# A change to a kernel

A Trainium2 kernel in Tile for eight cores. Each change is traced through the code before it is run; then its result is given, and at the end why.

## The reference

~~~python
import numpy as np
import jax
import jax.numpy as jnp
def _softmax(x, axis=-1):
    return jax.nn.softmax(x, axis=axis)
def _gelu(x):
    return jax.nn.gelu(x, approximate=True)
def _silu(x):
    return jax.nn.silu(x)
def _sigmoid(x):
    return jax.nn.sigmoid(x)
def _layernorm(x, axis=-1, eps=1e-05):
    m = jnp.mean(x, axis=axis, keepdims=True)
    v = jnp.var(x, axis=axis, keepdims=True)
    return (x - m) / jnp.sqrt(v + eps)
def _scatter_add(tgt, idx, src, axis=0):
    return tgt.at[idx].add(src)
def _segment_sum(src, seg, n):
    return jax.ops.segment_sum(src, seg, n)
kernel_name = 'mk_seq_postln_d1_jaxref_r8_bfee4a'
def setup_float32(seed: int=0):
    np.random.seed(seed)
    _w = jnp.asarray
    def _L0_attn_setup():
        import jax, jax.numpy as jnp
        import numpy as np
        B, L, D, H = (2, 256, 128, 16)
        C = D // H
        SCALE = 1.0 / np.sqrt(D).astype(np.float32)
        key = jax.random.key(0)
        ks = jax.random.split(key, 5)
        return {'x': jax.random.normal(ks[0], (B, L, D), dtype=jnp.float32), 'w_qkv': jax.random.normal(ks[1], (3 * D, D), dtype=jnp.float32) * (1.0 / np.sqrt(D)), 'b_qkv': jax.random.normal(ks[2], (3 * D,), dtype=jnp.float32) * 0.02, 'w_o': jax.random.normal(ks[3], (D, D), dtype=jnp.float32) * (1.0 / np.sqrt(D)), 'b_o': jax.random.normal(ks[4], (D,), dtype=jnp.float32) * 0.02}
    _L0_attn_in = _L0_attn_setup()
    def _L0_ffn_setup():
        import jax, jax.numpy as jnp
        import numpy as np
        NUM_EXPERTS = 8
        N_EMBD = 128
        D_FF = 4 * N_EMBD
        B, S = (4, 256)
        key = jax.random.key(0)
        ks = jax.random.split(key, 6)
        x = jax.random.normal(ks[0], (B, S, N_EMBD), dtype=jnp.float32)
        gate_w = jax.random.normal(ks[1], (N_EMBD, NUM_EXPERTS), dtype=jnp.float32) * 0.02
        w1 = jax.random.normal(ks[2], (NUM_EXPERTS, N_EMBD, D_FF), dtype=jnp.float32) * 0.02
        b1 = jnp.zeros((NUM_EXPERTS, D_FF), dtype=jnp.float32)
        w2 = jax.random.normal(ks[3], (NUM_EXPERTS, D_FF, N_EMBD), dtype=jnp.float32) * 0.02
        b2 = jnp.zeros((NUM_EXPERTS, N_EMBD), dtype=jnp.float32)
        return {'x': x, 'gate_w': gate_w, 'w1': w1, 'b1': b1, 'w2': w2, 'b2': b2}
    _L0_ffn_in = _L0_ffn_setup()
    _d = {'L0_attn_x': _L0_attn_in['x'], 'L0_attn_w_qkv': _L0_attn_in['w_qkv'], 'L0_attn_b_qkv': _L0_attn_in['b_qkv'], 'L0_attn_w_o': _L0_attn_in['w_o'], 'L0_attn_b_o': _L0_attn_in['b_o'], 'L0_ffn_gate_w': _L0_ffn_in['gate_w'], 'L0_ffn_w1': _L0_ffn_in['w1'], 'L0_ffn_b1': _L0_ffn_in['b1'], 'L0_ffn_w2': _L0_ffn_in['w2'], 'L0_ffn_b2': _L0_ffn_in['b2']}
    _x0 = _d['L0_attn_x']
    _d['L0_attn_x'] = jax.random.normal(jax.random.fold_in(jax.random.key(0), 1), (8, 512, 128), dtype=_x0.dtype)
    del _x0
    return _d
def reference_float32(L0_attn_x, L0_attn_w_qkv, L0_attn_b_qkv, L0_attn_w_o, L0_attn_b_o, L0_ffn_gate_w, L0_ffn_w1, L0_ffn_b1, L0_ffn_w2, L0_ffn_b2):
    def _L0_attn_ref(x, w_qkv, b_qkv, w_o, b_o):
        import jax, jax.numpy as jnp
        import numpy as np
        B, L, D, H = (2, 256, 128, 16)
        C = D // H
        SCALE = 1.0 / np.sqrt(D).astype(np.float32)
        b, l, d = x.shape
        h, c = (H, d // H)
        qkv = jnp.einsum('bld,ed->ble', x, w_qkv) + b_qkv
        q, k, v = jnp.split(qkv, 3, axis=-1)
        q = q.reshape(b, l, h, c)
        k = k.reshape(b, l, h, c)
        v = v.reshape(b, l, h, c)
        attn = jax.nn.softmax(jnp.einsum('blhc,bmhc->bhlm', q, k) * SCALE, axis=-1)
        heads = jnp.einsum('bhlm,bmhc->blhc', attn, v).reshape(b, l, d)
        return jnp.einsum('bld,ed->ble', heads, w_o) + b_o + x
    def _L0_ffn_ref(x, gate_w, w1, b1, w2, b2):
        import jax, jax.numpy as jnp
        import numpy as np
        NUM_EXPERTS = 8
        N_EMBD = 128
        D_FF = 4 * N_EMBD
        B, S = (4, 256)
        Bb, Ss, D = x.shape
        x_flat = x.reshape(-1, D)
        router_logits = x_flat @ gate_w
        router_probs = jax.nn.softmax(router_logits, axis=-1)
        expert_idx = jnp.argmax(router_probs, axis=-1)
        expert_w = jnp.take_along_axis(router_probs, expert_idx[:, None], axis=1)[:, 0]
        out = jnp.zeros_like(x_flat)
        for e in range(NUM_EXPERTS):
            h = jax.nn.gelu(x_flat @ w1[e] + b1[e], approximate=False)
            y = h @ w2[e] + b2[e]
            sel = expert_idx == e
            out = out + jnp.where(sel, expert_w, 0.0)[:, None] * y
        return out.reshape(Bb, Ss, D)
    x = L0_attn_x
    x = _layernorm(x + _L0_attn_ref(x, L0_attn_w_qkv, L0_attn_b_qkv, L0_attn_w_o, L0_attn_b_o), axis=-1)
    x = _layernorm(x + _L0_ffn_ref(x, L0_ffn_gate_w, L0_ffn_w1, L0_ffn_b1, L0_ffn_w2, L0_ffn_b2), axis=-1)
    return x
_drawn_inputs = setup_float32
def setup_float32(seed=0):
    import zlib
    import numpy as np
    out = dict(_drawn_inputs(seed))
    spreads = {'L0_ffn_b1': (0.0, 0.8), 'L0_ffn_b2': (0.0, 0.477)}
    factors = {'L0_attn_b_qkv': 4.89,
     'L0_attn_b_o': 5.421,
     'L0_ffn_gate_w': 3.068,
     'L0_ffn_w1': 6.179,
     'L0_ffn_w2': 5.617}
    for name, (base, spread) in spreads.items():
        noise = np.random.default_rng([zlib.crc32(name.encode()), seed]).standard_normal(out[name].shape)
        drawn = base * np.exp(spread * noise) if base else spread * noise
        out[name] = jnp.asarray(drawn.astype(out[name].dtype))
    for name, factor in factors.items():
        out[name] = (out[name] * factor).astype(out[name].dtype)
    return out
def setup_inputs():
    return {k: jnp.asarray(v).astype(jnp.bfloat16) for k, v in setup_float32(0).items()}
def reference(**inputs):
    out = reference_float32(**{k: v.astype(jnp.float32) for k, v in inputs.items()})
    return jax.tree.map(lambda v: v.astype(jnp.bfloat16), out)
~~~

## The kernel

This version passes the check below. Parts that the changes do not touch are left out, as marked.

~~~python
import numpy as np
import concourse.bass as bass
import concourse.tile as tile
from concourse import mybir
from concourse.libnrt import get_dma_mask_from_physical, PhysicalAddress, ArmIdentity
BF = mybir.dt.bfloat16
F16 = mybir.dt.float16
F32 = mybir.dt.float32
I32 = mybir.dt.int32
U32 = mybir.dt.uint32
AF = mybir.ActivationFunctionType
OP = mybir.AluOpType
AX = mybir.AxisListType
ET = mybir.EngineType
# ... lines 15 to 17 left out
NS = 3
# ... lines 19 to 21 left out
def phys_of(arm, logical):
    for k in range(128):
        a = ArmIdentity(arm.node_id_4 * 128 + k, n=512 if arm.node_id_4 else 128)
        if a.logical == logical:
            return k
    raise AssertionError
def kernel(tc, ins, outs):
# ... lines 29 to 31 left out
    wqkv, bqkv = ins["L0_attn_w_qkv"], ins["L0_attn_b_qkv"]
    wo, bo = ins["L0_attn_w_o"], ins["L0_attn_b_o"]
    gw, w1, b1, w2, b2 = (ins["L0_ffn_" + k] for k in ("gate_w", "w1", "b1", "w2", "b2"))
    ar = np.arange(128)
    cf = np.zeros((128, 3 * 128 + 4 + 8 + 8), np.float32)
    cf[:, 0:128] = np.eye(128)
    cf[:, 128:256] = ar[:, None] < ar[None, :]
    cf[:, 256:384] = (ar[:, None] // 8) == (ar[None, :] // 8)
    for i in range(4):
        cf[:, 384 + i] = ((ar // 8) % 4 == i)
    for e in range(8):
        cf[:, 388 + e] = ar + CAP * e
        cf[0, 396 + e] = CAP * e
    cf_d = nc.inline_tensor(cf, name="constf")
    from contextlib import ExitStack
    with ExitStack() as st:
        P1 = st.enter_context(tc.tile_pool(name="p1", bufs=1))
        PW = st.enter_context(tc.tile_pool(name="pw", bufs=3))
        PP = st.enter_context(tc.tile_pool(name="pp", bufs=8))
        psS = st.enter_context(tc.tile_pool(name="psS", bufs=2, space=bass.MemoryType.PSUM))
        psN = st.enter_context(tc.tile_pool(name="psN", bufs=1, space=bass.MemoryType.PSUM))
        psM = st.enter_context(tc.tile_pool(name="psM", bufs=3, space=bass.MemoryType.PSUM))
        nc.scalar.preload_act_table_set("natural_log_exp_and_others")
        def T(shape, dt, name):
            return P1.tile(shape, dt, name=name)
        x_sb = T([128, 4, 128], BF, "x_sb")
        nc.sync.dma_start(out=x_sb[:], in_=x[0].rearrange("(p t) d -> p t d", p=128))
        wq_sb = T([128, 3, 128], BF, "wq_sb")
        nc.scalar.dma_start(out=wq_sb[:], in_=wqkv[:, :].rearrange("(t p) d -> p t d", p=128))
        bq_sb = T([128, 3], BF, "bq_sb")
        nc.sync.dma_start(out=bq_sb[:], in_=bqkv[:].rearrange("(t p) -> p t", p=128))
        cst = T([128, 404], F32, "cst")
        nc.sync.dma_start(out=cst[:], in_=cf_d[:, :])
        wo_sb = T([128, 128], BF, "wo_sb")
        nc.sync.dma_start(out=wo_sb[:], in_=wo[:, :])
        gw_sb = T([128, 8], BF, "gw_sb")
        nc.sync.dma_start(out=gw_sb[:], in_=gw[:, :])
        w1_sb = T([128, 8, 512], BF, "w1_sb")
# ... lines 70 to 76 stand in the diff
        iof = T([128, 128], F32, "iof")
        idb = T([128, 128], BF, "idb")
        z32 = T([128, 512], BF, "z32")
# ... lines 80 to 86 stand in the diff
        ones16 = T([128, 128], F16, "ones16")
# ... lines 88 to 95 stand in the diff
            for n, s in enumerate(srcs):
                nc.tensor.transpose(ps[:, n * 128:(n + 1) * 128], s, idb[:])
            copy(dst, ps[:, 0:128 * len(srcs)])
        xT = T([128, 512], BF, "xT")
        wT = T([128, 384], BF, "wT")
        qT = T([128, 512], BF, "qT")
        kT = T([128, 512], BF, "kT")
        kTm = T([128, 4, 512], BF, "kTm")
        def proj(k):
            ps = psM.tile([128, 512], F32, name="ps_q", tag="m")
            nc.tensor.matmul(ps[:], lhsT=wT[:, k * 128:(k + 1) * 128], rhs=xT[:], start=True, stop=True)
            return ps
        with tc.manual_schedule(engines={ET.Activation, ET.PE, ET.DVE, ET.Pool}):
            nc.gpsimd.iota(iof[:], pattern=[[1, 128]], base=0, channel_multiplier=-1, allow_small_or_imprecise_dtypes=True)
            nc.vector.memset(z32[:], 0.0)
            nc.vector.tensor_scalar(idb[:], iof[:], 0.0, None, op0=OP.is_equal)
            warm = psS.tile([128, 2, 512], F32, name="S")
            for k in range(8):
                nc.tensor.matmul(warm[:, k % 2, :], lhsT=z32[:, 0:128], rhs=z32[:], start=True, stop=True)
            nc.gpsimd.memset(vz[:].rearrange("p a b c -> p (a b c)").bitcast(U32), 0)
            nc.gpsimd.tensor_copy(bqf[:], bq_sb[:])
            nc.vector.memset(onz[:], 0.0)
# ... lines 118 to 125 stand in the diff
            nc.vector.memset(ones16[:], 1.0)
            nc.vector.memset(onr[:], 0.0)
            nc.vector.memset(onr[0:1, :], 1.0)
            nc.vector.memset(onr[32:33, :], 1.0)
            transp(xT[:], [x_sb[:, t, :] for t in range(4)], nc.vector.tensor_copy)
            transp(wT[:, 128:256], [wq_sb[:, 1, :]], nc.scalar.copy)
            transp(wT[:, 0:128], [wq_sb[:, 0, :]], nc.scalar.copy)
            psk = proj(1)
            psq = proj(0)
            nc.vector.tensor_scalar(kTm[:, 0, :], psk[:], bqf[:, 1:2], cst[:, 384:385], op0=OP.add, op1=OP.mult)
# ... lines 136 to 146 stand in the diff
                sl = slice(mc * 128, (mc + 1) * 128)
                nc.tensor.matmul(psv[:, sl], lhsT=xT[:, sl], rhs=wT[:, 256:384], start=True, stop=True)
            for i in range(4):
                src = psv[:].rearrange("p (m j c) -> p m j c", m=4, j=4)[:, :, :, 8 * i:8 * i + 8]
                dst = vz[:, i].rearrange("p m (j c) -> p m j c", j=4)[:, :, :, 8 * i:8 * i + 8]
                nc.vector.tensor_copy(dst, src)
                if i < 3:
                    nc.vector.tensor_scalar(kTm[:, i + 1, :], kT[:], cst[:, 385 + i:386 + i], None, op0=OP.mult)
        WG = T([128, 136], BF, "WG")
        WGl = T([128, 8], BF, "WGl")
        XG = T([128, 136], BF, "XG")
        brow = T([128, 136], BF, "brow")
        csn = T([128, 8], F32, "csn")
        trib = T([128, 128], BF, "trib")
        blkb = T([128, 128], BF, "blkb")
# ... lines 162 to 178 stand in the diff
            nc.gpsimd.iota(iota8[:], pattern=[[1, 8]], base=0, channel_multiplier=0, allow_small_or_imprecise_dtypes=True)
            nc.gpsimd.iota(iosl[:], pattern=[[1, 8 * CAP]], base=0, channel_multiplier=0, allow_small_or_imprecise_dtypes=True)
# ... lines 181 to 189 stand in the diff
            nc.tensor.matmul(psg[:, 0:8], lhsT=wo_sb[:], rhs=gw_sb[:], start=True, stop=True)
            nc.tensor.matmul(psg[:, 8:16], lhsT=onesb[:], rhs=gw_sb[:], start=True, stop=True)
            nc.vector.tensor_copy(WG[:, 128:136], psg[:, 0:8])
            nc.vector.tensor_tensor(WGl[:], psg[:, 0:8], WG[:, 128:136], op=OP.subtract)
            nc.vector.tensor_scalar(csn[:], psg[:, 8:16], -1.0, None, op0=OP.mult)
        def derived_b():
            psb = psM.tile([1, 136], F32, name="ps_br", tag="m")
            kw = dict(skip_group_check=True)
            nc.tensor.matmul(psb[:, 0:128], lhsT=bo_sb[:], rhs=idb[:], start=True, stop=False, **kw)
            nc.tensor.matmul(psb[:, 128:136], lhsT=bo_sb[:], rhs=gw_sb[:], start=False, stop=False, **kw)
            nc.tensor.matmul(psb[:, 128:136], lhsT=bq_sb[:, 2:3], rhs=WGl[:], start=False, stop=False, **kw)
            nc.tensor.matmul(psb[:], lhsT=bq_sb[:, 2:3], rhs=WG[:], start=False, stop=True, **kw)
            nc.vector.tensor_copy(brow[0:1, :], psb[:])
            nc.vector.tensor_tensor(brow[32:33, :], psb[:], brow[0:1, :], op=OP.subtract)
        def guard(n):
            ps = psM.tile([128, 512], F32, name="ps_bd", tag="m")
            nc.tensor.matmul(ps[:], lhsT=blkb[:], rhs=sq[:, n, :], start=True, stop=True)
            nc.vector.tensor_reduce(mm[:, n:n + 1], ps[:], axis=AX.X, op=OP.max)
            if n == 1:
                nc.vector.tensor_tensor(bd[:], mm[:, 0:1], mm[:, 1:2], op=OP.mult)
        def guard_flag():
            db = T([128, 128], BF, "db")
            nc.vector.tensor_scalar(db[:], idb[:], bd[:], None, op0=OP.mult)
            ps2 = psM.tile([128, 128], F32, name="ps_bd2", tag="m")
            nc.tensor.matmul(ps2[:], lhsT=onesb[:], rhs=db[:], start=True, stop=True)
            bm = T([128, 1], F32, "bm")
            nc.vector.tensor_reduce(bm[:], ps2[:], axis=AX.X, op=OP.max)
# ... lines 217 to 224 stand in the diff
        headsT = T([128, 512], BF, "headsT")
        x1 = T([128, 5, 128], F32, "x1")
        x1b = T([128, 5, 128], BF, "x1b")
        pw_ = T([128, 5], F32, "pw_")
        oh = T([128, 5, 8], BF, "oh")
        yo = T([128, 4, 128], BF, "yo")
        perm = T([128, NS, 8 * CAP], BF, "perm")
        posT = T([128, NS * 128], F16, "posT")
        def qk(u):
            c, i, jp = u // 8, (u // 2) % 4, u % 2
            S = psS.tile([128, 2, 512], F32, name="S")
            for mc in range(4):
                for hh in range(2):
                    r = slice(32 * (2 * jp + hh), 32 * (2 * jp + hh) + 32)
                    nc.tensor.matmul(S[:, hh, mc * 128:(mc + 1) * 128], lhsT=kTm[r, i, mc * 128:(mc + 1) * 128],
                                     rhs=qT[r, c * 128:(c + 1) * 128], start=True, stop=True,
                                     tile_position=(32 * (2 * jp + hh), 0))
            pt = PP.tile([128, 2, 512], BF, name="pt")
            nc.scalar.activation(pt[:], S[:], AF.Exp, scale=SCALE)
# ... lines 244 to 261 stand in the diff
                    r = slice(32 * j, 32 * j + 32)
                    nc.tensor.matmul(nd[r, 0:256], lhsT=z32[:, 0:32], rhs=z32[:, 0:256], start=False, stop=True,
                                     tile_position=(0, 32 * j), **kw)
        def norm_rc(nd, fast):
            rc = PW.tile([128, 128], F32, name="rc")
            if fast:
                lg = PW.tile([128, 128], F32, name="lg")
                nc.scalar.activation(lg[:], nd[:, 128:256], AF.Ln)
                nc.scalar.activation(rc[:], lg[:], AF.Exp, scale=-1.0)
            else:
                nc.vector.reciprocal(rc[:], nd[:, 128:256])
            return rc
        def norm_mul(t, nd, rc):
            nc.vector.tensor_tensor(headsT[:, t * 128:(t + 1) * 128], nd[:, 0:128], rc[:], op=OP.mult)
        def z_mm(t, xt=None, ht=None):
            sl = slice(t * 128, (t + 1) * 128)
            xt = xT[:, sl] if xt is None else xt
            ht = headsT[:, sl] if ht is None else ht
            pz = psM.tile([128, 136], F32, name="ps_z", tag="m")
            kw = dict(skip_group_check=True)
            nc.tensor.matmul(pz[:], lhsT=xt, rhs=XG[:], start=True, stop=False, **kw)
            nc.tensor.matmul(pz[:], lhsT=onr[:], rhs=brow[:], start=False, stop=False, **kw)
# ... lines 284 to 297 stand in the diff
            L = PW.tile([128, 8], F32, name="L")
            nc.vector.scalar_tensor_tensor(L[:], csn[:], mv[:, 0:1], pz[:, 128:136], op0=OP.mult, op1=OP.add)
            mx = PW.tile([128, 8], F32, name="mx")
            nc.vector.max(mx[:], L[:])
            ix = PW.tile([128, 8], U32, name="ix")
            nc.vector.max_index(ix[:], mx[:], L[:])
            ixf = PW.tile([128, 1], F32, name="ixf")
            nc.vector.tensor_copy(ixf[:], ix[:, 0:1])
            nc.vector.tensor_scalar(oh[:, t, :], iota8[:], ixf[:], None, op0=OP.is_equal)
            return L, mx
        def x1_out(t, pz, mv, rs, which):
            dst = x1b if which == 0 else x1
            nc.vector.tensor_scalar(dst[:, t, :], pz[:, 0:128], mv[:, 0:1], rs[:], op0=OP.subtract, op1=OP.mult)
        def prob_pow(L, mx, rs):
            Ls = PW.tile([128, 8], F32, name="Ls")
            nc.vector.tensor_scalar(Ls[:], L[:], mx[:, 0:1], rs[:], op0=OP.subtract, op1=OP.mult)
            ex = PW.tile([128, 8], F32, name="ex")
            nc.gpsimd.tensor_tensor(ex[:], ebase[:], Ls[:], op=OP.pow)
            return ex
        def prob_sum(t, ex):
            sm = PW.tile([128, 1], F32, name="sm")
            nc.vector.reduce_sum(sm[:], ex[:], axis=AX.X)
            nc.vector.reciprocal(pw_[:, t:t + 1], sm[:])
        def post_dve(t, pz):
            mv, rs = ln_stats(pz[:, 0:128])
            L, mx = onehot(t, pz, mv)
            x1_out(t, pz, mv, rs, 0)
            x1_out(t, pz, mv, rs, 1)
            return prob_pow(L, mx, rs)
        def rank_mm(t):
            pk = psM.tile([128, 8], F32, name="ps_k", tag="m")
            nc.tensor.matmul(pk[:], lhsT=onr[:], rhs=baser[:], start=True, stop=False)
            for tt in range(t):
                nc.tensor.matmul(pk[:], lhsT=onesb[:], rhs=oh[:, tt, :], start=False, stop=False)
            nc.tensor.matmul(pk[:], lhsT=trib[:], rhs=oh[:, t, :], start=False, stop=True)
            return pk
        def rank_dve(t, pk):
            jk = PW.tile([128, 8], F32, name="jk")
            pos = PW.tile([128, 1], F32, name="pos")
            nc.vector.scalar_tensor_tensor(jk[:], pk[:], 1.0, oh[:, t, :], op0=OP.mult, op1=OP.mult, accum_out=pos[:])
            nc.vector.tensor_scalar(perm[:, t, :], iosl[:], pos[:], None, op0=OP.is_equal)
            dp = PW.tile([128, 128], F16, name="dp")
            nc.vector.tensor_scalar(dp[:], id16[:], pos[:], None, op0=OP.mult)
            return dp
        def pos_bc(t, dp):
            pp = psM.tile([128, 128], F32, name="ps_p", tag="m")
            nc.tensor.matmul(pp[:], lhsT=ones16[:], rhs=dp[:], start=True, stop=True)
            sl = slice(t * 128, (t + 1) * 128)
            nc.vector.tensor_copy(posT[:, sl], pp[:])
        def build_permT(es):
            for e in es:
                nc.vector.tensor_scalar(permT[0:CAP, e, :], posT[0:CAP, :], cst[0:CAP, 388 + e:389 + e], None, op0=OP.is_equal)
        xs = T([128, 8 * CAP], BF, "xs")
        permT = T([128, 8, NS * 128], BF, "permT")
        H = 4 * CAP
        def gather_mm(h):
            ps = psM.tile([128, H], F32, name="ps_g", tag="m")
            for t in range(NS):
                nc.tensor.matmul(ps[:], lhsT=x1b[:, t, :], rhs=perm[:, t, h * H:(h + 1) * H],
                                 start=(t == 0), stop=(t == NS - 1))
            return ps
        def gather_ev(h, ps):
            nc.vector.tensor_scalar(xs[:, h * H:(h + 1) * H], ps[:], 1.0, None, op0=OP.add)
        def overflow():
            ps = psM.tile([128, 8], F32, name="ps_c", tag="m")
            for t in range(NS):
                nc.tensor.matmul(ps[:], lhsT=onesb[:], rhs=oh[:, t, :], start=(t == 0), stop=(t == NS - 1))
# ... lines 365 to 373 stand in the diff
            for k in range(2):
                e = 2 * e2 + k
                for c in range(4):
                    nc.tensor.matmul(S[:, k, c * CAP:(c + 1) * CAP], lhsT=w1p[:, e, c * 128:(c + 1) * 128],
                                     rhs=xs[:, e * CAP:(e + 1) * CAP], start=True, stop=True)
            nc.scalar.activation(hs[:, 2 * e2:2 * e2 + 2].rearrange("p a b c -> p a (b c)"), S[:, :, 0:4 * CAP], AF.Gelu)
        ysb = T([128, 8, 128], BF, "ysb")
        def ffn2_sparse_mm(ps, h, ks):
            for k in ks:
                e = 4 * h + k
                for c in range(4):
                    nc.tensor.matmul(ps[0:CAP, k, :], lhsT=hs[:, e, c, :], rhs=w2_sb[:, e, c, :],
                                     start=(c == 0), stop=(c == 3))
        def ffn2_sparse_ev(ps, h):
            nc.vector.tensor_tensor(ysb[0:CAP, 4 * h:4 * h + 4, :], ps[0:CAP], b2bc[0:CAP, 4 * h:4 * h + 4, :], op=OP.add)
        def combine_mm(t):
            ps = psN.tile([128, 128], F32, name="ps_cb", tag="nd")
            for e in range(8):
                nc.tensor.matmul(ps[:], lhsT=permT[0:CAP, e, t * 128:(t + 1) * 128], rhs=ysb[0:CAP, e, :],
                                 start=(e == 0), stop=(e == 7))
            return ps
        def combine_acc(t, ps):
            a = PW.tile([128, 128], F32, name="acc_s")
            nc.vector.scalar_tensor_tensor(a[:], ps[:], pw_[:, t:t + 1], x1[:, t, :], op0=OP.mult, op1=OP.add)
            return a
        def final_out(dst, a, mv, rs):
            nc.vector.tensor_scalar(dst, a[:], mv[:, 0:1], rs[:], op0=OP.subtract, op1=OP.mult)
        x1T = T([128, 128], BF, "x1T")
        def x1_transpose(t):
            ps = psM.tile([128, 128], BF, name="ps_xt", tag="m")
            nc.tensor.transpose(ps[:], x1b[:, t, :], idb[:])
            nc.vector.tensor_scalar(x1T[:], ps[:], 1.0, None, op0=OP.add)
        def ffn1_dense(e2):
            S = psS.tile([128, 2, 512], F32, name="S")
            for k in range(2):
                e = e2 * 2 + k
                for c in range(4):
                    nc.tensor.matmul(S[:, k, c * 128:(c + 1) * 128], lhsT=w1p[:, e, c * 128:(c + 1) * 128],
                                     rhs=x1T[:], start=True, stop=True)
# ... lines 413 to 418 stand in the diff
            psg = psM.tile([8, 128], F32, name="ps_gt", tag="m")
            nc.tensor.transpose(psg[:], G[:], cst[:, 0:128])
            GT = PW.tile([8, 128], BF, name="GT")
# ... lines 422 to 428 stand in the diff
            psy = psM.tile([128, 2, 128], F32, name="ps_y", tag="m")
            for k in range(2):
                for c in range(4):
                    nc.tensor.matmul(psy[:, k, :], lhsT=h[:, k, c * 128:(c + 1) * 128], rhs=w2_sb[:, 2 * e2 + k, c, :],
                                     start=(c == 0), stop=(c == 3))
            return psy
        def ffn2_dense_acc(e2, psy, G, acc):
            for k in range(2):
                e = 2 * e2 + k
                nc.vector.scalar_tensor_tensor(acc[:], psy[:, k, :], G[:, e:e + 1], acc[:], op0=OP.mult, op1=OP.add)
        def ffn2_dense(e2, h, G, acc):
            ffn2_dense_acc(e2, ffn2_dense_mm(e2, h), G, acc)
        def exact_tile(t):
            qf = T([128, 128], BF, "qf")
            nc.vector.tensor_copy(qf[:], qT[:, bass.ds(t * 128, 128)])
            xf = T([128, 128], BF, "xf")
            nc.vector.tensor_copy(xf[:], xT[:, bass.ds(t * 128, 128)])
            ph = psM.tile([128, 128], F32, name="ps_h", tag="m")
            for j in range(4):
                for i in range(4):
                    r = slice(32 * j, 32 * j + 32)
                    d0 = 32 * j + 8 * i
                    S = psS.tile([128, 2, 512], F32, name="S")
                    nc.tensor.matmul(S[:, 0, :], lhsT=qf[r, :], rhs=kTm[r, i, :], start=True, stop=True,
                                     tile_position=(32 * j, 0))
                    m = PW.tile([128, 1], F32, name="em")
                    nc.vector.reduce_max(m[:], S[:, 0, :], axis=AX.X)
                    nm = PW.tile([128, 1], F32, name="enm")
                    nc.vector.tensor_scalar(nm[:], m[:], -SCALE, None, op0=OP.mult)
                    pe = PP.tile([128, 2, 512], BF, name="pt")
                    dn = PW.tile([128, 1], F32, name="edn")
                    nc.scalar.activation(pe[:, 0, :], S[:, 0, :], AF.Exp, bias=nm[:], scale=SCALE, accum_out=dn[:])
                    rd = PW.tile([128, 1], F32, name="erd")
                    nc.vector.reciprocal(rd[:], dn[:])
                    nc.vector.tensor_scalar(pe[:, 0, :], pe[:, 0, :], rd[:], None, op0=OP.mult)
                    pst = psM.tile([128, 512], BF, name="ps_et", tag="m")
                    for mc in range(4):
                        nc.tensor.transpose(pst[:, mc * 128:(mc + 1) * 128], pe[:, 0, mc * 128:(mc + 1) * 128], idb[:])
                    nc.vector.tensor_copy(pe[:, 1, :], pst[:])
                    for mc in range(4):
                        nc.tensor.matmul(ph[:, d0:d0 + 8], lhsT=pe[:, 1, mc * 128:(mc + 1) * 128],
                                         rhs=vz[:, i, mc, d0:d0 + 8], start=(mc == 0), stop=(mc == 3))
            hb = PW.tile([128, 128], BF, name="hb")
            nc.vector.tensor_copy(hb[:], ph[:])
            hf = T([128, 128], BF, "hf")
            transp(hf[:], [hb[:]], nc.vector.tensor_copy)
            prob_sum(4, post_dve(4, z_mm(4, xf[:], hf[:])))
            x1_transpose(4)
            G, acc = dense_init(4)
# ... lines 478 to 509 stand in the diff
                for u in (2 * P + 2, 2 * P + 3):
                    if u < 32:
                        pts[u] = qk(u)
            def attn_av(P):
                c, i = P // 4, P % 4
                if i == 0:
                    nds[c] = psN.tile([128, 512], F32, name="nd", tag="nd")
                av(nds[c], i, (pts.pop(2 * P), pts.pop(2 * P + 1)))
            folds = {2: (0,), 3: (1,), 4: (2,), 6: (3,), 7: (4,), 8: (5,), 10: (6,), 11: (7,)}
            for P in range(15):
                attn_qk(P)
                c, i = P // 4 - 1, P % 4
                if i != 0:
                    if i == 1:
                        attn_av(P - 1)
                    attn_av(P)
                if i == 3:
                    norm_mul(P // 4, nds[P // 4], norm_rc(nds[P // 4], False))
                if P == 0:
# ... lines 529 to 542 stand in the diff
                    pos_bc(c, dp[c])
                    prob_sum(c, ex[c])
                if P == 14:
                    overflow()
# ... lines 547 to 568 stand in the diff
            ys0 = psM.tile([128, 4, 128], F32, name="ps_ys", tag="m")
            ffn2_sparse_mm(ys0, 0, (0, 1))
            hd = [ffn1_dense(0)]
            prob_sum(3, ex3)
# ... lines 573 to 589 stand in the diff
            ffn2_dense(2, hd[2], G3, acc3)
            a2 = combine_acc(2, combine_mm(2))
# ... lines 592 to 607 stand in the diff
~~~

## The check

Each version is built for the chip and then run in the instruction-level simulator with its race detector on. The run must end, and the outputs must be finite and agree with the reference within bounds. A version can fail by a data race, a semaphore race, a deadlock, NaN or inf, wrong values, a read of memory that it has not written, or a refusal by the build. The simulator fills memory that was never written with NaN and refuses most reads of bytes that still belong to an earlier tile. Tile gives a tile its slot at its first write; tiles of one tag take their slots in the order in which the code first writes them, while other ready work may be reordered; a deadlock over slots is found when the kernel is built.

## Change 1, to the kernel above

~~~diff
--- before.py
+++ after.py
@@ -70,7 +70,8 @@
         nc.sync.dma_start(out=w1_sb[:], in_=w1[:, :, :].rearrange("e p f -> p e f"))
         bo_sb = T([128, 1], BF, "bo_sb")
         nc.sync.dma_start(out=bo_sb[:], in_=bo[:].rearrange("(e o) -> e o", o=1))
-        b1r = T([128, 8, 512], BF, "b1r")
+        b1bc = T([128, 8, 512], BF, "b1bc")
+        wd = T([128, 8, 512], BF, "wd")
         w2_sb = T([128, 8, 4, 128], BF, "w2_sb")
         b2_sb = T([8, 128], BF, "b2_sb")
         b2bc = T([128, 8, 128], BF, "b2bc")
@@ -80,7 +81,6 @@
         onz = T([128, 4, 32], BF, "onz")
         vz = T([128, 4, 4, 128], BF, "vz")
         nones = T([128, 128], BF, "nones")
-        onr128 = T([128, 128], BF, "onr128")
         mhalf = T([128, 1], F32, "mhalf")
         ebase = T([128, 8], F32, "ebase")
         onesb = T([128, 128], BF, "onesb")
@@ -88,8 +88,7 @@
         onr = T([128, 128], BF, "onr")
         iota8 = T([128, 8], F32, "iota8")
         iosl = T([128, 8 * CAP], F16, "iosl")
-        landA = T([128, 8, NS, 128], BF, "landA")
-        landB = T([128, 8, 128], BF, "landB")
+        land = T([128, 8, 4, 128], BF, "land")
         bqf = T([128, 3], F32, "bqf")
         def transp(dst, srcs, copy):
             ps = psM.tile([128, 512], BF, name="ps_t", tag="m")
@@ -118,8 +117,6 @@
             for i in range(4):
                 nc.vector.memset(onz[:, i, 8 * i:8 * i + 8], 1.0)
             nc.vector.memset(nones[:], -1.0 / 128)
-            nc.vector.memset(onr128[:], 0.0)
-            nc.vector.memset(onr128[0:1, :], 1.0 / 128)
             nc.vector.memset(mhalf[:], -0.5)
             nc.vector.memset(ebase[:], float(np.e))
             nc.vector.memset(onesb[:], 1.0)
@@ -136,11 +133,10 @@
             nc.scalar.activation(qT[:], psq[:], AF.Identity, bias=bqf[:, 0:1])
             nc.scalar.activation(kT[:], psk[:], AF.Identity, bias=bqf[:, 1:2])
             transp(wT[:, 256:384], [wq_sb[:, 2, :]], nc.vector.tensor_copy)
-            nc.gpsimd.memset(b1r[:].rearrange("p a b -> p (a b)").bitcast(U32), 0)
+        nc.sync.dma_start(out=b1bc[:], in_=b1[:, :].rearrange("(o e) f -> o e f", o=1).broadcast_to([128, 8, 512]))
         nc.sync.dma_start(out=w2_sb[:], in_=w2[:, :, :].rearrange("e (c p) d -> p e c d", p=128))
         nc.sync.dma_start(out=b2_sb[:], in_=b2[:, :])
         nc.sync.dma_start(out=b2bc[:], in_=b2[:, :].rearrange("(o e) d -> o e d", o=1).broadcast_to([128, 8, 128]))
-        nc.sync.dma_start(out=b1r[0:1], in_=b1[:, :].rearrange("(o e) f -> o e f", o=1))
         def v_proj():
             psv = psM.tile([128, 512], F32, name="ps_v", tag="m")
             for mc in range(4):
@@ -162,17 +158,15 @@
         id16 = T([128, 128], F16, "id16")
         baser = T([128, 8], BF, "baser")
         flag = T([128, 1], I32, "flag")
-        fmask = T([128, 64], U32, "fmask")
-        yoX = T([128, 4, 128], BF, "yoX")
         fb = T([128, 1], F32, "fb")
         w1p = T([128, 8, 512], BF, "w1p")
         sq = T([128, 2, 512], BF, "sq")
         mm = T([128, 2], F32, "mm")
         bd = T([128, 1], F32, "bd")
-        def pool_consts():
-            nc.gpsimd.tensor_copy(blkb[:], cst[:, 256:384])
-            nc.gpsimd.tensor_tensor(sq[:, 0, :], qT[:], qT[:], op=OP.mult)
-            nc.gpsimd.tensor_tensor(sq[:, 1, :], kT[:], kT[:], op=OP.mult)
+        def pool_wd(es):
+            for e in es:
+                nc.gpsimd.tensor_tensor(wd[:, e, :], w1_sb[:, e, :], b1bc[:, e, :], op=OP.subtract)
+        def pool_a():
             nc.gpsimd.memset(brow[:], 0.0)
             nc.gpsimd.tensor_scalar(XG[:, 0:128], cst[:, 0:128], 2.0, None, op0=OP.mult)
             nc.gpsimd.tensor_scalar(XG[:, 128:136], gw_sb[:], 2.0, None, op0=OP.mult)
@@ -181,9 +175,14 @@
             nc.gpsimd.tensor_copy(trib[:], cst[:, 128:256])
             nc.gpsimd.tensor_copy(baser[:], cst[:, 396:404])
             nc.gpsimd.tensor_copy(id16[:], cst[:, 0:128])
-            nc.gpsimd.memset(landA[:].rearrange("p a b c -> p (a b c)").bitcast(U32), 0)
-            nc.gpsimd.memset(yoX[:].rearrange("p a b -> p (a b)").bitcast(U32), 0)
-            nc.gpsimd.memset(landB[:].rearrange("p a b -> p (a b)").bitcast(U32), 0)
+            nc.gpsimd.tensor_copy(blkb[:], cst[:, 256:384])
+            pool_wd(range(5))
+        def pool_b():
+            pool_wd(range(5, 8))
+            nc.gpsimd.tensor_tensor(sq[:, 0, :], qT[:], qT[:], op=OP.mult)
+            nc.gpsimd.tensor_tensor(sq[:, 1, :], kT[:], kT[:], op=OP.mult)
+        def pool_c():
+            nc.gpsimd.memset(land[:].rearrange("p a b c -> p (a b c)").bitcast(U32), 0)
         def derived_a():
             transp(WG[:, 0:128], [wo_sb[:]], nc.vector.tensor_copy)
             psg = psM.tile([128, 16], F32, name="ps_wg", tag="m")
@@ -217,8 +216,7 @@
             nc.vector.tensor_scalar(fb[:], bm[:], (SAFE / SCALE) ** 2, None, op0=OP.is_gt)
         def fold_mm(e):
             ps = psM.tile([128, 512], F32, name="ps_w1", tag="m")
-            nc.tensor.matmul(ps[:], lhsT=nones[:], rhs=w1_sb[:, e, :], start=True, stop=False)
-            nc.tensor.matmul(ps[:], lhsT=onr128[:], rhs=b1r[:, e, :], start=False, stop=True)
+            nc.tensor.matmul(ps[:], lhsT=nones[:], rhs=wd[:, e, :], start=True, stop=True)
             return ps
         def fold_add(e, ps):
             nc.vector.tensor_tensor(w1p[:, e, :], ps[:], w1_sb[:, e, :], op=OP.add)
@@ -244,18 +242,14 @@
             return pt
         def av(nd, i, pts):
             kw = dict(skip_group_check=True)
-            if i == 0:
-                for j in range(4):
-                    r = slice(32 * j, 32 * j + 32)
-                    nc.tensor.matmul(nd[r, 0:256], lhsT=z32[:, 0:32], rhs=z32[:, 0:256], start=True, stop=False,
-                                     tile_position=(0, 32 * j), **kw)
             for mc in range(4):
                 for dn in range(2):
                     for j in range(4):
                         r = slice(32 * j, 32 * j + 32)
                         nc.tensor.matmul(nd[r, dn * 128:(dn + 1) * 128],
                                          lhsT=onz[:, i, :] if dn else vz[:, i, mc, r],
-                                         rhs=pts[j // 2][:, j % 2, mc * 128:(mc + 1) * 128], start=False, stop=False,
+                                         rhs=pts[j // 2][:, j % 2, mc * 128:(mc + 1) * 128],
+                                         start=(i == 0 and mc == 0 and dn == 0), stop=False,
                                          tile_position=(0, 32 * j), **kw)
             if i == 3:
                 for j in range(4):
@@ -284,14 +278,14 @@
             nc.tensor.matmul(pz[:, 128:136], lhsT=ht, rhs=WGl[:], start=False, stop=False, **kw)
             nc.tensor.matmul(pz[:], lhsT=ht, rhs=WG[:], start=False, stop=True, **kw)
             return pz
-        def ln_stats(src):
+        def ln_stats(src, mv=None, rs=None):
             bs = PW.tile([128, 6], F32, name="bs")
             nc.vector.bn_stats(bs[:], src)
-            mv = PW.tile([128, 2], F32, name="mv")
+            mv = PW.tile([128, 2], F32, name="mv") if mv is None else mv
             nc.vector.bn_aggr(mv[:], bs[:])
             ve = PW.tile([128, 1], F32, name="ve")
             nc.vector.tensor_scalar(ve[:], mv[:, 1:2], EPS, None, op0=OP.add)
-            rs = PW.tile([128, 1], F32, name="rs")
+            rs = PW.tile([128, 1], F32, name="rs") if rs is None else rs
             nc.gpsimd.tensor_tensor(rs[:], ve[:], mhalf[:], op=OP.pow)
             return mv, rs
         def onehot(t, pz, mv):
@@ -365,9 +359,6 @@
             cm = T([128, 1], F32, "cm")
             nc.vector.tensor_reduce(cm[:], ps[:], axis=AX.X, op=OP.max)
             nc.vector.tensor_scalar(flag[:], cm[:], float(CAP), fb[:], op0=OP.is_gt, op1=OP.max)
-            nc.vector.tensor_copy(fmask[:], flag[:].broadcast_to([128, 64]))
-        def pick(t):
-            nc.vector.copy_predicated(yo[:, t, :].bitcast(U32), fmask[:], yoX[:, t, :].bitcast(U32))
         hs = T([128, 8, 4, CAP], BF, "hs")
         def ffn1_sparse(e2):
             S = psS.tile([128, 2, 512], F32, name="S")
@@ -413,6 +404,9 @@
             h = PP.tile([128, 2, 512], BF, name="pt")
             nc.scalar.activation(h[:], S[:], AF.Gelu)
             return h
+        acc3 = T([128, 128], F32, "acc3")
+        mv3 = T([128, 2], F32, "mv3")
+        rs3 = T([128, 1], F32, "rs3")
         def dense_init(t):
             G = PW.tile([128, 8], F32, name="G")
             nc.vector.tensor_scalar(G[:], oh[:, t, :], pw_[:, t:t + 1], None, op0=OP.mult)
@@ -422,7 +416,7 @@
             nc.vector.tensor_copy(GT[:], psg[:])
             psb = psM.tile([128, 128], F32, name="ps_b", tag="m")
             nc.tensor.matmul(psb[:], lhsT=GT[:], rhs=b2_sb[:], start=True, stop=True)
-            acc = PW.tile([128, 128], F32, name="acc")
+            acc = acc3
             nc.vector.tensor_tensor(acc[:], psb[:], x1[:, t, :], op=OP.add)
             return G, acc
         def ffn2_dense_mm(e2, h):
@@ -478,32 +472,15 @@
             for e2 in range(4):
                 ffn2_dense(e2, ffn1_dense(e2), G, acc)
             yt = T([128, 128], BF, "yt")
-            final_out(yt[:], acc, *ln_stats(acc[:]))
-            nc.vector.tensor_copy(yoX[:, bass.ds(t, 1), :].rearrange("p o d -> p (o d)"), yt[:])
+            ln_stats(acc[:], mv3, rs3)
+            final_out(yt[:], acc, mv3, rs3)
+            nc.vector.tensor_copy(yo[:, bass.ds(t, 1), :].rearrange("p o d -> p (o d)"), yt[:])
         def exact_all():
             with tc.For_i(0, 4, 1) as t:
                 exact_tile(t)
-        cc_cm = tc.collective(replica_groups=[list(range(8))], shared_outs=[landA[:], landB[:]], sems=2)
-        def send(cc, land, src, sem, first):
-            for arm in tc.SwitchCoreId([ET.Pool], n=128):
-                rank = arm.logical % 8
-                base = arm.logical - rank
-                root = phys_of(arm, base)
-                if rank != 0:
-                    pa = PhysicalAddress.from_phys(root)
-                    cc.remote_dma(land[:, rank], src, remote_sem=sem, pid=pa.pnc, routing_id=pa.rid,
-                                  dma_engine_mask=get_dma_mask_from_physical(int(arm) % 128, root))
-                else:
-                    if first:
-                        cc.wait_entry_barrier(synchronizes=[landA[:], landB[:]])
-                    inc = 0
-                    for r in range(1, 8):
-                        inc += bin(get_dma_mask_from_physical(phys_of(arm, base + r), int(arm) % 128)).count("1")
-                    cc.wait_inc(sem, inc, acquire=[land[:]])
         with tc.manual_schedule(engines={ET.Activation, ET.PE, ET.DVE, ET.Pool}):
             pts = {0: qk(0), 1: qk(1)}
-            pool_consts()
-            cc = cc_cm.__enter__()
+            pool_a()
             v_proj()
             nds, ex, dp = {}, {}, {}
             def attn_qk(P):
@@ -529,14 +506,18 @@
                     derived_a()
                 if P == 2:
                     derived_b()
-                if P in (5, 9):
-                    guard(P // 4 - 1)
-                if P == 12:
+                if P in (9, 10):
+                    guard(P - 9)
+                if P == 13:
                     guard_flag()
                 for e in folds.get(P, ()):
                     fold_add(e, fold_mm(e))
                 if c >= 0 and i == 0:
                     ex[c] = post_dve(c, z_mm(c))
+                    if c == 0:
+                        pool_b()
+                    if c == 1:
+                        pool_c()
                 if c >= 0 and i == 1:
                     dp[c] = rank_dve(c, rank_mm(c))
                 if c >= 0 and i == 2:
@@ -547,22 +528,19 @@
                     gather_ev(0, gather_mm(0))
             attn_av(15)
             rc3 = norm_rc(nds[3], True)
-            rv = nc.values_load(flag[0:1, 0:1], min_val=0, max_val=1, skip_runtime_bounds_check_because="0 or 1 by is_gt")
-            with tc.If(rv > 0, preferred_fallthrough_block=False):
-                exact_all()
+            g1 = gather_mm(1)
             norm_mul(3, nds[3], rc3)
             pz = z_mm(3)
             build_permT(range(0, 2))
             ffn1_sparse(0)
             ffn1_sparse(1)
             mv, rs = ln_stats(pz[:, 0:128])
+            gather_ev(1, g1)
+            x1_out(3, pz, mv, rs, 0)
             L, mx = onehot(3, pz, mv)
-            g1 = gather_mm(1)
-            x1_out(3, pz, mv, rs, 0)
             x1_transpose(3)
-            gather_ev(1, g1)
+            ex3 = prob_pow(L, mx, rs)
             x1_out(3, pz, mv, rs, 1)
-            ex3 = prob_pow(L, mx, rs)
             ffn1_sparse(2)
             ffn1_sparse(3)
             build_permT(range(2, 8))
@@ -573,17 +551,16 @@
             hd.append(ffn1_dense(1))
             ffn2_sparse_mm(ys0, 0, (2, 3))
             ffn2_sparse_ev(ys0, 0)
-            G3, acc3 = dense_init(3)
             hd.append(ffn1_dense(2))
+            G3, _ = dense_init(3)
+            ffn2_dense(0, hd[0], G3, acc3)
+            hd.append(ffn1_dense(3))
             ys1 = psM.tile([128, 4, 128], F32, name="ps_ys", tag="m")
-            ffn2_sparse_mm(ys1, 1, (0, 1))
-            hd.append(ffn1_dense(3))
-            ffn2_sparse_mm(ys1, 1, (2, 3))
+            ffn2_sparse_mm(ys1, 1, (0, 1, 2, 3))
             ffn2_sparse_ev(ys1, 1)
-            ffn2_dense(0, hd[0], G3, acc3)
+            ffn2_dense(1, hd[1], G3, acc3)
             a0 = combine_acc(0, combine_mm(0))
             f0 = ln_stats(a0[:])
-            ffn2_dense(1, hd[1], G3, acc3)
             a1 = combine_acc(1, combine_mm(1))
             f1 = ln_stats(a1[:])
             final_out(yo[:, 0, :], a0, *f0)
@@ -592,16 +569,31 @@
             f2 = ln_stats(a2[:])
             final_out(yo[:, 1, :], a1, *f1)
             ffn2_dense(3, hd[3], G3, acc3)
-            f3 = ln_stats(acc3[:])
+            ln_stats(acc3[:], mv3, rs3)
             final_out(yo[:, 2, :], a2, *f2)
-            for t in range(NS):
-                pick(t)
-            send(cc, landA, yo[:, 0:NS, :], cc.sems[0], True)
-            final_out(yo[:, 3, :], acc3, *f3)
-            pick(3)
-            send(cc, landB, yo[:, 3, :], cc.sems[1], False)
-            cc_cm.__exit__(None, None, None)
+            rv = nc.values_load(flag[0:1, 0:1], min_val=0, max_val=1, skip_runtime_bounds_check_because="0 or 1 by is_gt")
+            with tc.If(rv > 0, preferred_fallthrough_block=False):
+                exact_all()
+            final_out(yo[:, 3, :], acc3, mv3, rs3)
+        with tc.collective(replica_groups=[list(range(8))], shared_outs=[land[:]], sems=2) as cc:
+            parts = (slice(0, NS), slice(NS, 4))
+            for arm in tc.SwitchCoreId([ET.Pool], n=128):
+                rank = arm.logical % 8
+                base = arm.logical - rank
+                root = phys_of(arm, base)
+                if rank != 0:
+                    pa = PhysicalAddress.from_phys(root)
+                    for sem, sl in zip(cc.sems, parts):
+                        cc.remote_dma(land[:, rank, sl], yo[:, sl], remote_sem=sem, pid=pa.pnc, routing_id=pa.rid,
+                                      dma_engine_mask=get_dma_mask_from_physical(int(arm) % 128, root))
+                else:
+                    cc.wait_entry_barrier(synchronizes=[land[:]])
+                    for sem, sl in zip(cc.sems, parts):
+                        inc = 0
+                        for r in range(1, 8):
+                            inc += bin(get_dma_mask_from_physical(phys_of(arm, base + r), int(arm) % 128)).count("1")
+                        cc.wait_inc(sem, inc, acquire=[land[:, :, sl]])
         ov = out[:, :, :].rearrange("r (p t) d -> p r t d", p=128)
         nc.sync.dma_start(out=ov[:, 0], in_=yo[:])
-        nc.sync.dma_start(out=ov[:, 1:8, 0:NS], in_=landA[:, 1:8])
-        nc.scalar.dma_start(out=ov[:, 1:8, NS], in_=landB[:, 1:8])
+        nc.sync.dma_start(out=ov[:, 1:8, 0:NS], in_=land[:, 1:8, 0:NS])
+        nc.scalar.dma_start(out=ov[:, 1:8, NS:4], in_=land[:, 1:8, NS:4])
~~~

### Trace

1. The diff, hunk by hunk.
- `b1r` becomes `b1bc` [128, 8, 512] BF; `wd` of the same size is added.
- `onr128` goes, with its two memsets.
- `landA`, `landB` become `land` [128, 8, 4, 128]; `fmask`, `yoX`, `pick` go.
- The zero memset and partition-0 DMA of `b1r` become one DMA of `b1` broadcast to 128 partitions.
- `pool_consts` splits into `pool_a`, `pool_b`, `pool_c`, with eight Pool subtractions into `wd`.
- `fold_mm`: two matmuls become one over `wd`, tag "m".
- `av`: the opening zero matmuls go; `start` moves to i=0, mc=0, dn=0 (tag "nd").
- `ln_stats` may take its tiles; `acc3`, `mv3`, `rs3` become fixed.
- Exact path: writes `yo` directly, and its `If` moves to the end.
- `guard` moves to P=9, 10, `guard_flag` to P=13; the tail is reordered.
- The collective is opened after the compute; output DMAs read slices of `land`.

2. Buffers. Removed per partition: 8192 + 6144 + 2048 + 256 + 256 + 1024 = 17920 bytes, and three `acc` slots of 512. Added: 3 × 8192 + 512 + 8 + 4 = 25100. Net growth is about 5.5 KiB. The largest printed items (among them five 8 KiB weight-like tiles, `land`, 16 KiB of `pt`, 6 KiB of `permT`, 4 KiB each of `vz` and `kTm`) stay far below roughly 208 KiB, so space is not in doubt.

3. Does each `wd` slice exist before its fold? `pool_a` runs before the loop and writes e = 0..4; folds at P=2, 3, 4, 6, 7 use 0..4. `pool_b` is called at P=4 (c=0, i=0) and writes e = 5..7; folds at P=8, 10, 11 use these. Operands are `w1_sb` and `b1bc`, both filled by DMA earlier in the code. Pool touches only SBUF here. Ordering and initialization hold.

4. What does the fold compute? Consumers first. `gather_ev` has `nc.vector.tensor_scalar(xs[...], ps[:], 1.0, None, op0=OP.add)`, and `x1_transpose` also adds 1.0. So the activation fed to FFN1 is x1 + 1, where x1 is a layernorm output whose sum over 128 features is about zero.
`fold_add` makes w1p[p,f] = w1[p,f] + c[f], the same c on all partitions. Then sum over p of (x1 + 1)·w1p = x1·w1 + colsum(w1) + 128·c. For this to equal x1·w1 + b1, c must be (b1 − colsum(w1))/128.

5. The old lines: `nones` is −1/128 everywhere, giving −colsum/128. `onr128` had 1/128 in row 0 only and `b1r` held `b1` in row 0 only, giving +b1/128. That is exactly the required c, so the passing code agrees with the derivation.

6. The new line: `lhsT=nones[:], rhs=wd[:, e, :]`, with wd[p,f] = w1[p,f] − b1[f] on every one of 128 partitions, since `b1bc` is `.broadcast_to([128, 8, 512])`. The product is −(1/128)·(colsum − 128·b1) = −colsum/128 + b1. So c holds b1, not b1/128.
Is there a division elsewhere? The printed memset is still `nc.vector.memset(nones[:], -1.0 / 128)`, it is over the full tile, and the subtraction takes `b1bc` unscaled. `fold_add` adds `ps` plainly. None is present. The pre-activation becomes x1·w1 + 128·b1.

7. Does it matter for the data? `spreads` gives `L0_ffn_b1` base 0.0 and spread 0.8, so `setup_float32` replaces the zeros by 0.8 × noise. A typical pre-activation of order one plus 0.8·n is shifted by 127 × 0.8, about 100. GELU then passes about 100 or 0 per hidden unit by the sign of b1, whatever the token. The second layernorm normalizes a sum dominated by this expert constant. The result stays finite but is unlike the reference. With zero b1 the error would be invisible; here it reaches every expert and token, sparse and dense alike.

8. `av`: do lost zero matmuls lose the accumulation? For quadrant j, the first write is dn=0 with start, clearing the bank's bits on quadrant j; dn=1, mc=0 then meets clear bits in columns 128..255 and overwrites; mc=1..3 and i=1..3 add. Each lhsT is 32 columns wide, so all partitions are written. The Trainium skill's PSUM page states that groups in different quadrants of one bank are independent, and that a matmul without the flag overwrites where the bit is clear. Nothing breaks.

9. Guard order: `sq` is written in `pool_b` at P=4 and read at P=9, 10; `bd` is complete at 10, read at 13; `fb` is read by `overflow` at 14. `blkb` is written in `pool_a`. All writes precede their reads.

10. Tail slots of "m" (3): `g1`, `pz`, then `ps_xt`. `gather_ev(1, g1)` frees the first before the transpose is needed; `x1_out(3, pz, mv, rs, 1)` frees `pz`; `ys0` follows. `ys0` is evacuated before `dense_init(3)`, so `psg`, `psb` and `psy` get slots. `ffn1_sparse(2)` follows `gather_ev(1)`. No cycle appears in this part.

11. Fallback: with the flag set, the loop's last trip t=3 leaves `acc3`, `mv3`, `rs3` for tile 3, and the later `final_out(yo[:, 3, :], ...)` recomputes that same row. Tiles 0..2 are overwritten in `yo` by `bass.ds(t, 1)`. Consistent.

12. Collective: `land` is zeroed by Pool at P=8, before the context opens; rank 0 waits on the two semaphores separately and acquires `land[:, :, sl]` for each; the two output DMAs read slots 0..2 and 3, both covered. The entry barrier names `land`. Each semaphore still has one waiter and one kind of sender, so no mixing of increments is visible.

13. Weighing: the b1 scale fault of steps 4 to 7 is certain on every schedule, and no printed line yields a build refusal, a race or a stall ahead of it. The forecast is finite but wrong outputs, with the hidden bias counted 128 times.

Verdict before the run: it gives wrong values (chance of passing: 3 in 100).

### Result

The version gave wrong values.

~~~text
AssertionError: relative error 1.122425e+00 > 2e-2
assert 1.1224254788874364 < 0.02
~~~

## Trying a fix

Step 6 found this fault. The relative error 1.122425e+00 against 2e-2 is that unscaled `b1bc`, subtracted into `wd` and summed over 128 partitions. The repair here divides `b1bc` by 128 but leaves `nones` at -1/128, which the `w1_sb` part needs; `pool_wd` serves every fold.

~~~diff
--- before.py
+++ after.py
@@ -166,4 +166,5 @@
         def pool_wd(es):
             for e in es:
+                nc.gpsimd.tensor_scalar(b1bc[:, e, :], b1bc[:, e, :], 1.0 / 128, None, op0=OP.mult)
                 nc.gpsimd.tensor_tensor(wd[:, e, :], w1_sb[:, e, :], b1bc[:, e, :], op=OP.subtract)
         def pool_a():
~~~

Scaling by a power of two is exact here, so the fold yields (b1 - colsum)/128 and FFN1 sees `b1` once. Each slice is scaled once, and Tile orders it between the DMA and the subtraction. No tile is added. Rounding `wd` to BF should shift a pre-activation by only about 0.002. The remaining risk is a value fault, for example in `av` or the tail, that the large error hid. Chance of passing: 90 in 100.

The patched version passed the check.

The run confirms that `b1` now counts once and that nothing the large error hid fails this check; the patched version was not run on a chip. The patch cures the fault and keeps `b1bc`, `wd` and the single fold matmul. Its cost is one more Pool operation per expert and a rounding of `b1`/128 into every row of `wd`. Scaling inside the subtraction would be another place to mend.

## Why change 1 failed

The rule is arithmetic on the code: a matmul sums over all the partitions of its operands, 128 in this fold, so a value that stands in every row counts 128 times here. With `nones` at −1/128, the rows of `wd` have to sum to colsum(w1) − b1, which takes b1/128 in each of 128 rows or `b1` in a single row.

Before the change, two facts kept the count at one: `onr128` was 1/128 in row 0 and zero in all others, and `b1r` was zero outside row 0. The change removed both: the broadcast put `b1` in every row, and `nones`, −1/128 in every row, took the place of `onr128`. A chip computes the same sums, so it would be wrong there too (not run).

The trace in hindsight. The forecast was right, and by the real cause. Steps 4 to 6 decided it, and they hold. Step 7 tied it to the non-zero `b1`; its shift, 127 × 0.8 = 101.6, fits "about 100".

The counts in step 2 hold: 17920 bytes removed plus three `acc` slots of 512 (1536), 25100 added, net 5644, about 5.5 KiB.

Step 12 says that rank 0 "waits on the two semaphores separately". `cc.wait_inc` as written there only declares a count; the output DMAs that read the acquired slices of `land` do the waiting. Its conclusion stands.

The patched version keeps the new `av` start flags, guard order, tail and collective, so its pass supports steps 8 to 10 and 12 in the simulator. Whether that run took the fallback of step 11 is not shown, so step 11 rests on the code alone.

To carry over. When a bias is moved into an operand that a matmul contracts over partitions, count how many partitions carry it and multiply by the stationary value: one row with 1/128 and 128 rows with 1/128 differ by a factor of 128.
